# Earlier, finer-grained prefetch, statistics and normalisation of the next image pair in a hand-synchronised convolution and patch-spectrum pipeline

A Trainium2 kernel in raw Bass, reviewed for correctness before it was run.

## The reference

~~~python
import numpy as np
import jax
import jax.numpy as jnp
def _softmax(x, axis=-1):
    return jax.nn.softmax(x, axis=axis)
def _gelu(x):
    return jax.nn.gelu(x, approximate=True)
def _silu(x):
    return jax.nn.silu(x)
def _sigmoid(x):
    return jax.nn.sigmoid(x)
def _layernorm(x, axis=-1, eps=1e-5):
    m = jnp.mean(x, axis=axis, keepdims=True)
    v = jnp.var(x, axis=axis, keepdims=True)
    return (x - m) / jnp.sqrt(v + eps)
def _scatter_add(tgt, idx, src, axis=0):
    return tgt.at[idx].add(src)
def _segment_sum(src, seg, n):
    return jax.ops.segment_sum(src, seg, n)
kernel_name = 'mk_conv_preact_d2_conv_nchw64_3ab5a7'
def setup_inputs(seed: int = 0):
    np.random.seed(seed)
    _w = jnp.asarray
    def _rec_inputs():
        import jax
        import jax.numpy as jnp
        _gk = jax.random.key(seed)
        x = -0.0002091 + 1 * jax.random.normal(jax.random.fold_in(_gk, 1), (32, 64, 112, 112), jnp.float32)
        return x
    x = _rec_inputs()
    def _L0_conv_setup():
        import jax, jax.numpy as jnp
        import numpy as np
        STRIDE = 1
        PADDING = 1
        key = jax.random.key(seed)
        k1, k2 = jax.random.split(key)
        inp = jax.random.normal(k1, (32, 64, 112, 112), dtype=jnp.float32)
        fan_out = 64 * 3 * 3
        weight = jax.random.normal(k2, (64, 64, 3, 3), dtype=jnp.float32) * jnp.sqrt(2.0 / fan_out)
        alpha = jnp.ones((64, 1, 1, 1), dtype=jnp.float32)
        return {'input': inp, 'weight': weight, 'alpha': alpha}
    _L0_conv_all = _L0_conv_setup()
    _L0_conv_in = {k: v for k, v in _L0_conv_all.items() if k in ('weight', 'alpha', )}
    del _L0_conv_all
    def _L1_conv_setup():
        import jax, jax.numpy as jnp
        from jax import lax
        import numpy as np
        B, DIM, HF, H, W, P = (4, 64, 128, 256, 256, 8)
        key = jax.random.key(seed)
        k0, k1, k2, k3, k4 = jax.random.split(key, 5)
        C2 = 2 * HF
        x = jax.random.normal(k0, (B, DIM, H, W), dtype=jnp.float32)
        w_in = jax.random.normal(k1, (C2, DIM), dtype=jnp.float32) * 0.05
        w_dw = jax.random.normal(k2, (C2, 1, 3, 3), dtype=jnp.float32) * 0.1
        fft_filt = 1.0 + 0.1 * jax.random.normal(k3, (C2, 1, 1, P, P // 2 + 1), dtype=jnp.float32)
        w_out = jax.random.normal(k4, (DIM, HF), dtype=jnp.float32) * 0.05
        return {'x': x, 'w_in': w_in, 'w_dw': w_dw, 'fft_filt': fft_filt, 'w_out': w_out}
    _L1_conv_all = _L1_conv_setup()
    _L1_conv_in = {k: v for k, v in _L1_conv_all.items() if k in ('w_in', 'w_dw', 'fft_filt', 'w_out', )}
    del _L1_conv_all
    return {
        "x": x,
        "L0_conv_weight": _L0_conv_in["weight"],
        "L0_conv_alpha": _L0_conv_in["alpha"],
        "L1_conv_w_in": _L1_conv_in["w_in"],
        "L1_conv_w_dw": _L1_conv_in["w_dw"],
        "L1_conv_fft_filt": _L1_conv_in["fft_filt"],
        "L1_conv_w_out": _L1_conv_in["w_out"],
    }
def reference(x, L0_conv_weight, L0_conv_alpha, L1_conv_w_in, L1_conv_w_dw, L1_conv_fft_filt, L1_conv_w_out):
    import jax
    import jax.numpy as jnp
    def _L0_conv_ref(input, weight, alpha):
        import jax, jax.numpy as jnp
        import numpy as np
        STRIDE = 1
        PADDING = 1
        sign = jnp.where(weight >= 0, 1.0, -1.0).astype(weight.dtype)
        binary_weight = sign * alpha
        bw = jax.lax.stop_gradient(binary_weight - weight) + weight
        out = jax.lax.conv_general_dilated(input, bw, window_strides=(STRIDE, STRIDE), padding=((PADDING, PADDING), (PADDING, PADDING)), dimension_numbers=('NCHW', 'OIHW', 'NCHW'))
        return out
    def _L1_conv_ref(x, w_in, w_dw, fft_filt, w_out):
        import jax, jax.numpy as jnp
        from jax import lax
        import numpy as np
        B, DIM, HF, H, W, P = (4, 64, 128, 256, 256, 8)
        h = jnp.einsum('oc,bchw->bohw', w_in, x)
        b, c, hh, ww = h.shape
        hp = h.reshape(b, c, hh // P, P, ww // P, P).transpose(0, 1, 2, 4, 3, 5)
        f = jnp.fft.rfft2(hp.astype(jnp.float32)) * fft_filt
        hp = jnp.fft.irfft2(f, s=(P, P))
        h = hp.transpose(0, 1, 2, 4, 3, 5).reshape(b, c, hh, ww)
        h = lax.conv_general_dilated(h, w_dw, (1, 1), 'SAME', feature_group_count=c, dimension_numbers=('NCHW', 'OIHW', 'NCHW'))
        x1, x2 = jnp.split(h, 2, axis=1)
        g = jax.nn.gelu(x1, approximate=False) * x2
        return jnp.einsum('oc,bchw->bohw', w_out, g)
    def _gn(v, G=32, eps=1e-5):
        B_, C_, H_, W_ = v.shape
        g = v.reshape(B_, G, C_ // G, H_, W_)
        m = jnp.mean(g, axis=(2, 3, 4), keepdims=True)
        s = jnp.var(g, axis=(2, 3, 4), keepdims=True)
        return ((g - m) / jnp.sqrt(s + eps)).reshape(v.shape)
    def _ln_c(v, eps=1e-6):
        m = jnp.mean(v, axis=1, keepdims=True)
        s = jnp.var(v, axis=1, keepdims=True)
        return (v - m) / jnp.sqrt(s + eps)
    def _ln_t(v, eps=1e-5):
        m = jnp.mean(v, axis=-1, keepdims=True)
        s = jnp.var(v, axis=-1, keepdims=True)
        return (v - m) / jnp.sqrt(s + eps)
    def _to_tokens(v):
        B_, C_, H_, W_ = v.shape
        return v.reshape(B_, C_, H_ * W_).transpose(0, 2, 1)
    def _from_tokens(t, like):
        B_, C_, H_, W_ = like.shape
        return t.transpose(0, 2, 1).reshape(B_, C_, H_, W_)
    x = x + _L0_conv_ref(_gn(x), L0_conv_weight, L0_conv_alpha)
    x = x + _L1_conv_ref(_gn(x), L1_conv_w_in, L1_conv_w_dw, L1_conv_fft_filt, L1_conv_w_out)
    return x
_drawn_inputs = setup_inputs
def setup_inputs(seed=0):
    import zlib
    import numpy as np
    out = dict(_drawn_inputs(seed))
    spreads = {'L0_conv_alpha': (1.0, 0.2)}
    factors = {'L1_conv_w_in': 8.0, 'L1_conv_w_dw': 8.0, 'L1_conv_fft_filt': 8.0, 'L1_conv_w_out': 8.0}
    for name, (base, spread) in spreads.items():
        noise = np.random.default_rng([zlib.crc32(name.encode()), seed]).standard_normal(out[name].shape)
        drawn = base * np.exp(spread * noise) if base else spread * noise
        out[name] = jnp.asarray(drawn.astype(out[name].dtype))
    for name, factor in factors.items():
        out[name] = (out[name] * factor).astype(out[name].dtype)
    return out
~~~

## The kernel before

This version passed the check below.

Parts that the change does not touch are left out, as marked.

~~~python
import numpy as np
import concourse.bass as bass
from concourse import mybir
from contextlib import ExitStack
F32 = mybir.dt.float32
F16 = mybir.dt.float16
ACT = mybir.ActivationFunctionType
ALU = mybir.AluOpType
P = 8
C = 64
C2 = 256
HC = 128
ROWS = P
BW = 2 * P
BPX = P * BW
GN_EPS = 1e-5
EXT = P + 2
NODES = 11
POINTS = NODES * NODES
CENTRE_FIRST = [(0, 0), (0, -1), (0, 1), (-1, 0), (-1, -1), (-1, 1), (1, 0), (1, -1), (1, 1)]
def patch_basis():
    r, s = np.meshgrid(np.arange(P), np.arange(P), indexing="ij")
    columns, picks = [], []
    for k2 in range(P // 2 + 1):
        edge = k2 in (0, P // 2)
        for k1 in range(P // 2 + 1 if edge else P):
            angle = 2 * np.pi * (k1 * r + k2 * s) / P
            mirror = (-k1) % P if edge else k1
            for wave in (np.cos(angle), np.sin(angle)):
                norm = np.sqrt((wave ** 2).sum())
                if norm > 1e-6:
                    columns.append((wave / norm).reshape(-1))
                    picks.append((k1 * (P // 2 + 1) + k2, mirror * (P // 2 + 1) + k2))
    basis = np.stack(columns, axis=1)
    assert basis.shape == (P * P, P * P) and np.allclose(basis.T @ basis, np.eye(P * P))
    return basis, picks
def toom_cook():
# ... lines 38 to 45 left out
    wanted = np.zeros((P * 3, EXT))
    for k, (i, j) in enumerate((i, j) for i in range(P) for j in range(3)):
        wanted[k, i + j] = 1
    back = np.linalg.lstsq(products, wanted, rcond=None)[0].T
    least = np.array([np.abs(column[np.abs(column) > 1e-9]).min() for column in back.T])
    short = np.round(back / least * 4) / 4
    assert np.allclose(short * least, back, atol=1e-9)
    size = 2.0 ** np.round(np.log2(np.abs(short).max(axis=0)))
    norm = np.sqrt((samples_at ** 2).sum(axis=1))
    return samples_at / norm[:, None], taps_at * (least * size * norm)[:, None], 2 * short / size
def shape_constants():
    basis, picks = patch_basis()
    px = [(r * BW + patch * P + s) for patch in range(2) for r in range(P) for s in range(P)]
    forward = np.zeros((BPX, BPX))
    pick = np.zeros((P * (P // 2 + 1), BPX))
    for patch in range(2):
        at = px[patch * P * P:(patch + 1) * P * P]
        forward[np.ix_(at, range(patch * P * P, (patch + 1) * P * P))] = basis
        for f, (a, b) in enumerate(picks):
            pick[a, patch * P * P + f] += 0.5
            pick[b, patch * P * P + f] += 0.5
    samples_at, taps_at, back = toom_cook()
    nodes = np.zeros((P * P, 128))
    nodes[:, :POINTS] = basis.T @ np.kron(samples_at, samples_at).T
    taps = np.zeros((9, 128))
    flipped = np.kron(taps_at, taps_at).reshape(POINTS, 3, 3)[:, ::-1, ::-1].reshape(POINTS, 9) / 4
    taps[:, :POINTS] = flipped.T
    ext = np.zeros((128, EXT * EXT))
    ext[:POINTS] = np.kron(back, back).T
    assert np.array_equal(ext.astype(np.float16), ext)
    pair = np.kron(np.eye(HC // 2), np.full((2, 2), 0.5))
    return {"forward": forward, "pick": pick, "pair": pair, "apart": np.eye(HC) - pair, "identity": np.eye(HC),
            "nodes": np.concatenate([nodes, nodes]), "taps": taps, "ext": ext}
def build(nc, x, conv_w, alpha, w_in, w_dw, filt, w_out, forward, pick, pair, apart, identity, nodes, taps, ext, out):
    B, _, H, W = x.shape
    PAIRS = B // 2
    STRIPS = H // ROWS
    NBLK = W // BW
    NPX = ROWS * W
    HALF_ROWS = ROWS // 2
    TILE = HALF_ROWS * W
    PITCH = W + 2
    RING_STRIPS = 4
    RING = RING_STRIPS * ROWS
    NF = P * (P // 2 + 1)
    IMGS = 2
    YB = 3
    YC = PITCH // YB
    CARRY = YB * 2 * YC
    HALF_W = W // 2
    WIN = EXT - 1
    assert B % 4 == 0 and STRIPS == 14 and NBLK == 7 and YB * YC == PITCH
    MID, UP, OUT = 1, 2, 3
    LOADS = [(0, 0, 5), (0, 5, 10), (3, 10, STRIPS)]
    STAT_STEPS = {1: range(0, 3), 2: range(3, 7), 3: range(7, 10), 4: range(10, STRIPS)}
    GROUPX_STEP = 5
    NORM_STEPS = {6: (0, 1, 2), 7: (3, 4), 8: (5, 6), 9: (7, 8), 10: (9, 10), 11: (11, 12), 12: (13,)}
    CONV_FROM, CONV_TO = 6, 12
    GROUP1_STEP = 13
    GROUPS = [(0, 2), (2, 4), (4, 6), (6, 7)]
    HF_ORDER = (0, 3, 2, 1)
    VA_ORDER = (3, 0, 2, 1)
    VB_ORDER = (0, 3, 2, 1)
    V_BUF = [{3: 0, 0: 1, 2: 0, 1: 1}, {0: 2, 3: 2, 2: 0, 1: 1}]
    xp = x.rearrange("(n b) c h w -> n (b c) h w", b=IMGS)
    outp = out.rearrange("(n b) c h w -> n (b c) h w", b=IMGS)
    ctx = ExitStack()
    with ctx:
        def sb(name, shape, dt=F32):
            return ctx.enter_context(nc.sbuf_tensor(name, shape, dt))
        def sem(name):
            return ctx.enter_context(nc.semaphore(name))
        c_fwd = sb("c_fwd", [BPX, BPX])
        c_pair = sb("c_pair", [128, 128])
        c_apart = sb("c_apart", [128, 128])
        c_id = sb("c_id", [128, 128])
        c_nodes = sb("c_nodes", [128, 128])
        c_ext = sb("c_ext", [128, EXT, EXT], F16)
        alpha_sb = sb("alpha_sb", [128, 1])
        win_sb = sb("win_sb", [128, C2])
        wout_sb = sb("wout_sb", [HC, C])
        csign = sb("csign", [128, 9, C], F16)
        mult = sb("mult", [BPX, C2])
        smul = sb("smul", [128, C2])
        X = [sb("Xa", [128, H, W]), sb("Xb", [128, H, W])]
        S_hi = sb("S_hi", [128, RING, PITCH], F16)
        S_lo = sb("S_lo", [128, RING, PITCH], F16)
        n32 = sb("n32", [128, 2, ROWS, W])
        xn = sb("xn", [128, NBLK, ROWS, BW])
        xT = sb("xT", [BPX, NBLK, 128])
        xf = sb("xf", [128, NBLK, BPX])
        hf = sb("hf", [BPX, IMGS, NBLK, C2])
        v32 = sb("v32", [128, 3, 2, 2, C2])
        v_hi = sb("v_hi", [128, IMGS, 2, NBLK, C2], F16)
        v_lo = sb("v_lo", [128, IMGS, 2, NBLK, C2], F16)
        carry = sb("carry", [HC, IMGS, 2, YB, 2, YC])
        gel = sb("gel", [HC, YB, WIN, YC])
        g = sb("g", [HC, IMGS, WIN, PITCH])
        bn = sb("bn", [128, 2 * STRIPS, 6])
        agg_wait = sb("agg_wait", [128, 1])
        mvx = sb("mvx", [128, 2])
        groupx = sb("groupx", [128, 3])
        varx = sb("varx", [128, 1])
        vex = sb("vex", [128, 1])
        rstdx = sb("rstdx", [128, 1])
# ... lines 151 to 165 left out
        PS = ctx.enter_context(nc.psum_tensor("PS", [128, 8, 512], F32))
        BANK_P, BANK_Q, BANK_Z = 0, 2, 7
        Y = PS[:, 4:4 + YB, 0:EXT * YC].rearrange("p b (r c) -> p b r c", c=YC)
        Z = PS[:, BANK_Z, :]
# ... lines 170 to 172 left out
        dma_conv = sem("dma_conv")
        dma_x = [sem(f"dma_x{part}") for part in range(len(LOADS))]
        dma_out = sem("dma_out")
        pool_zero = sem("pool_zero")
# ... lines 177 to 201 left out
        pe_mult = sem("pe_mult")
        pe_smul = sem("pe_smul")
        pe_grpx = sem("pe_grpx")
        pe_grp1 = sem("pe_grp1")
        pe_conv = sem("pe_conv")
        pe_xT = sem("pe_xT")
        pe_xf = sem("pe_xf")
        pe_hf = sem("pe_hf")
        pe_v = [sem("pe_vA"), sem("pe_vB")]
        pe_y = sem("pe_y")
        pe_out = sem("pe_out")
        N_CONST = 15
        N_CONV = 4
        N_ZERO = 3
        def item(b, t, lag, prev, front):
            if t >= lag:
                return (b, t - lag, 0) if front else None
            return (b - 1, t - lag + STRIPS, 1) if prev else None
        def win_rows(s):
            return (1 if s == 0 else 0), (WIN if s == STRIPS - 1 else WIN - 1)
        Y_PAIR = 4 * (STRIPS - 1) + 2
        C_PAIR = 2 * (STRIPS - 1)
        def y_base(b, s, img):
            return b * Y_PAIR + 4 * s + img * (2 if s < STRIPS - 1 else 1)
        def y_free(b, s, img):
            return y_base(b, s, img) + (2 if s < STRIPS - 1 else 1)
        def c_count(b, s, img):
            return b * C_PAIR + 2 * (s - 1) + img + 1
        def conv_strips(t):
            return (2 * (t - CONV_FROM), 2 * (t - CONV_FROM) + 1) if CONV_FROM <= t <= CONV_TO else ()
        block = ctx.enter_context(nc.Block())
        @block.sync
        def _(sp):
            def load_x(n, par, part):
                rows = slice(LOADS[part][1] * ROWS, LOADS[part][2] * ROWS)
                sp.dma_start(X[par][:, rows, :].rearrange("p a b -> p (a b)"),
                             xp[n, :, rows, :].rearrange("c a b -> c (a b)")).then_inc(dma_x[part], 16)
            for part in range(len(LOADS)):
                load_x(0, 0, part)
            for r in range(IMGS):
                sp.dma_start(craw[r * C:(r + 1) * C], conv_w.rearrange("c t o -> c (t o)")).then_inc(dma_conv, 16)
                sp.dma_start(alpha_sb[r * C:(r + 1) * C], alpha).then_inc(dma_conv, 16)
            for dst, src in ((c_fwd[:], forward), (c_pick, pick), (c_pair[:], pair), (c_apart[:], apart), (c_id[:], identity),
                             (c_nodes[:], nodes), (c_taps, taps), (ext32, ext), (filt_sb, filt), (wdw_sb, w_dw),
                             (wout_sb[:], w_out), (win_sb[0:C], w_in), (win_sb[C:128], w_in)):
                sp.dma_start(dst, src).then_inc(dma_const, 16)
            def image(n, par, prev, front, more):
                for t in range(STRIPS if front else OUT):
                    if more and t == LOADS[0][0]:
                        if prev:
                            sp.wait_ge(dma_out, 16 * (n * STRIPS - OUT))
                        load_x(n + 1, 1 - par, 0)
                        load_x(n + 1, 1 - par, 1)
                    if more and t == LOADS[2][0]:
                        if prev:
                            sp.wait_ge(dma_out, 16 * (n * STRIPS))
                        load_x(n + 1, 1 - par, 2)
                    if strip := item(n, t, OUT, prev, front):
                        bb, s, back = strip
                        r0, r1 = win_rows(s)
                        rows = slice(s * ROWS - 1 + r0, s * ROWS - 1 + r1)
                        sp.wait_ge(dve_out, 2 * (bb * STRIPS + s) + 2)
                        sp.dma_start(outp[bb, :, rows, :].rearrange("c a b -> c (a b)"),
                                     X[(par + back) % 2][:, rows, :].rearrange("p a b -> p (a b)")).then_inc(dma_out, 16)
            image(0, 0, False, True, True)
            with sp.Fori(0, (PAIRS - 2) // 2) as two:
                image(sp.snap(two * 2 + 1), 1, True, True, True)
                image(sp.snap(two * 2 + 2), 0, True, True, True)
            image(PAIRS - 1, 1, True, True, False)
            image(PAIRS, 0, True, False, False)
            sp.wait_ge(dma_out, 16 * PAIRS * STRIPS)
        @block.gpsimd
        def _(pool):
            nc.gpsimd.memset(S_hi[:], 0.0).then_inc(pool_zero, 1)
            nc.gpsimd.memset(S_lo[:], 0.0).then_inc(pool_zero, 1)
            nc.gpsimd.memset(m_half[:], -0.5).then_inc(pool_zero, 1)
            pool.wait_ge(pool_zero, N_ZERO)
            def rstd_x(n):
                pool.wait_ge(dve_grpx, n * 4 + 3)
                nc.gpsimd.tensor_tensor(rstdx[:], vex[:], m_half[:], ALU.pow).then_inc(pool_rstdx, 1)
            def rstd_1(n):
                pool.wait_ge(dve_grp1, n * 4 + 3)
                nc.gpsimd.tensor_tensor(rstd1[:], ve1[:], m_half[:], ALU.pow).then_inc(pool_rstd1, 1)
            def low_strip(n, j):
                row = j % RING_STRIPS * ROWS
                pool.wait_ge(act_shi, n * STRIPS + j + 1)
                nc.gpsimd.tensor_tensor(S_lo[:, row:row + ROWS, 1:1 + W], n32[:, j % 2],
                                        S_hi[:, row:row + ROWS, 1:1 + W], ALU.subtract).then_inc(pool_slo, 1)
            def low_nodes(b, s, img, grp):
                k0, k1 = GROUPS[grp]
                at = (VA_ORDER, VB_ORDER)[img].index(grp)
                pool.wait_ge(act_vhi[img], 4 * (b * STRIPS + s) + at + 1)
                nc.gpsimd.tensor_tensor(v_lo[:, img, :, k0:k1, :], v32[:, V_BUF[img][grp], :, 0:k1 - k0, :],
                                        v_hi[:, img, :, k0:k1, :], ALU.subtract).then_inc(pool_vlo[img], 1)
            def image(n, par, prev, front, more):
                for t in range(STRIPS if front else OUT):
                    mid = item(n, t, MID, prev, front)
                    norm = NORM_STEPS.get(t, ()) if more else ()
                    if mid:
                        low_nodes(mid[0], mid[1], 0, 3)
                    for j in norm[:-1]:
                        low_strip(n + 1, j)
                    if mid:
                        low_nodes(mid[0], mid[1], 0, 0)
                        low_nodes(mid[0], mid[1], 0, 2)
                    if more and t == GROUPX_STEP:
                        rstd_x(n + 1)
                    if more and t == GROUP1_STEP:
                        rstd_1(n + 1)
                    if mid:
                        low_nodes(mid[0], mid[1], 1, 0)
                        low_nodes(mid[0], mid[1], 0, 1)
                    for j in norm[-1:]:
                        low_strip(n + 1, j)
                    if mid:
                        low_nodes(mid[0], mid[1], 1, 3)
                        low_nodes(mid[0], mid[1], 1, 2)
                        low_nodes(mid[0], mid[1], 1, 1)
            rstd_x(0)
            for j in range(STRIPS):
                low_strip(0, j)
            rstd_1(0)
            image(0, 0, False, True, True)
            with pool.Fori(0, (PAIRS - 2) // 2) as two:
                image(pool.snap(two * 2 + 1), 1, True, True, True)
                image(pool.snap(two * 2 + 2), 0, True, True, True)
            image(PAIRS - 1, 1, True, True, False)
            image(PAIRS, 0, True, False, False)
        @block.scalar
        def _(act):
            def normalise_strip(n, par, j, first):
                row = j % RING_STRIPS * ROWS
                if j == 0:
                    act.wait_ge(dve_grpx, n * 4 + 4)
                if j >= 2 or not first:
                    act.wait_ge(pool_slo, n * STRIPS + j - 1 if j >= 2 else n * STRIPS)
                src = X[par][:, j * ROWS:(j + 1) * ROWS, :]
                nc.scalar.activation(n32[:, j % 2], src, ACT.Identity, bias=nbx[:], scale=rstdx[:])
                if j >= RING_STRIPS:
                    act.wait_ge(pe_conv, n * STRIPS + j - RING_STRIPS + 2)
                elif j == 0 and not first:
                    act.wait_ge(pe_conv, n * STRIPS)
                nc.scalar.activation(S_hi[:, row:row + ROWS, 1:1 + W], src, ACT.Identity, bias=nbx[:],
                                     scale=rstdx[:]).then_inc(act_shi, 1)
            def normalise_patches(n, par, s, any_before):
                if s == 0:
                    act.wait_ge(dve_grp1, n * 4 + 4)
                if any_before:
                    act.wait_ge(pe_xT, n * STRIPS + s)
                nc.scalar.activation(xn[:].rearrange("p k r c -> p r k c"),
                                     X[par][:, s * ROWS:(s + 1) * ROWS, :].rearrange("p r (k c) -> p r k c", c=BW),
                                     ACT.Identity, bias=nb1[:], scale=rstd1[:]).then_inc(act_xn, 1)
            def pixels(n, s):
                act.wait_ge(pe_xT, n * STRIPS + s + 1)
                nc.scalar.activation(xT[:].rearrange("p k c -> p (k c)"), flat(BANK_P, NBLK * 128), ACT.Copy).then_inc(act_xT, 1)
            def spectrum(n, s):
                act.wait_ge(pe_xf, n * STRIPS + s + 1)
                nc.scalar.activation(xf[:].rearrange("p k f -> p (k f)"), flat(BANK_P, NBLK * BPX), ACT.Copy).then_inc(act_xf, 1)
            def high_nodes(b, s, img, grp):
                k0, k1 = GROUPS[grp]
                at = (VA_ORDER, VB_ORDER)[img].index(grp)
                i = b * STRIPS + s
                act.wait_ge(dve_v[img], 4 * i + at + 1)
                if at == 0 and not (isinstance(i, int) and i == 0):
                    act.wait_ge(pe_y, 4 * i - 2 + 2 * img)
                nc.scalar.activation(v_hi[:, img, :, k0:k1, :], v32[:, V_BUF[img][grp], :, 0:k1 - k0, :],
                                     ACT.Copy).then_inc(act_vhi[img], 1)
            def gelu(b, s, img):
                i = b * STRIPS + s
                r0, r1 = win_rows(s)
                if s:
                    act.wait_ge(dve_c0, c_count(b, s, img))
                else:
                    act.wait_ge(pe_y, 4 * i + 2 * img + 1)
                if img:
                    act.wait_ge(dve_y1, y_base(b, s, 0) + 1)
                elif s:
                    act.wait_ge(dve_y1, y_base(b, s - 1, 1) + 1)
                elif not (isinstance(b, int) and b == 0):
                    act.wait_ge(dve_y1, y_base(b - 1, STRIPS - 1, 1) + 1)
                nc.scalar.activation(gel[:, :, r0:r1, :], Y[:, :, r0:r1, :], ACT.Gelu).then_inc(act_y0, 1)
            def keep0(b, s, img):
                if s < STRIPS - 1:
                    nc.scalar.activation(carry[:, img, 0], Y[:, :, P:EXT, :], ACT.Copy).then_inc(act_y0, 1)
            def image(n, par, prev, front, more):
                for t in range(STRIPS if front else OUT):
                    mid = item(n, t, MID, prev, front)
                    up = item(n, t, UP, prev, front)
                    norm = NORM_STEPS.get(t, ()) if more else ()
                    if up:
                        gelu(up[0], up[1], 0)
                    if front:
                        pixels(n, t)
                    if up:
                        keep0(up[0], up[1], 0)
                    for j in norm[:-1]:
                        normalise_strip(n + 1, 1 - par, j, False)
                    if mid:
                        high_nodes(mid[0], mid[1], 0, 3)
                        high_nodes(mid[0], mid[1], 0, 0)
                    if up:
                        gelu(up[0], up[1], 1)
                        keep0(up[0], up[1], 1)
                    if mid:
                        high_nodes(mid[0], mid[1], 0, 2)
                        high_nodes(mid[0], mid[1], 1, 0)
                    if front:
                        spectrum(n, t)
                    if mid:
                        high_nodes(mid[0], mid[1], 0, 1)
                    if front and t < STRIPS - 1:
                        normalise_patches(n, par, t + 1, True)
                    elif front and more:
                        normalise_patches(n + 1, 1 - par, 0, True)
                    for j in norm[-1:]:
                        normalise_strip(n + 1, 1 - par, j, False)
                    if mid:
                        high_nodes(mid[0], mid[1], 1, 3)
                        high_nodes(mid[0], mid[1], 1, 2)
                        high_nodes(mid[0], mid[1], 1, 1)
            act.wait_ge(pool_zero, N_ZERO)
            for j in range(STRIPS):
                normalise_strip(0, 0, j, True)
            normalise_patches(0, 0, 0, False)
            image(0, 0, False, True, True)
            with act.Fori(0, (PAIRS - 2) // 2) as two:
                image(act.snap(two * 2 + 1), 1, True, True, True)
                image(act.snap(two * 2 + 2), 0, True, True, True)
            image(PAIRS - 1, 1, True, True, False)
            image(PAIRS, 0, True, False, False)
        @block.vector
        def _(dve):
            def stats_x(n, par, j):
                for part, (_, first, _) in enumerate(LOADS):
                    if j == first:
                        dve.wait_ge(dma_x[part], n * 16 + 16)
                for k in range(2):
                    rows = slice(j * ROWS + k * HALF_ROWS, j * ROWS + (k + 1) * HALF_ROWS)
                    nc.vector.bn_stats(bn[:, 2 * j + k, :], X[par][:, rows, :].rearrange("p a b -> p (a b)")).then_inc(dve_bnx, 1)
            def channels_x(n):
                dve.wait_ge(dve_bnx, n * 2 * STRIPS + 2 * STRIPS)
                nc.vector.memset(agg_wait[:], 0.0)
                nc.vector.bn_aggr(mvx[:], bn[:].rearrange("p a b -> p (a b)")).then_inc(dve_aggx, 1)
            def groups_x(n):
                dve.wait_ge(pe_grpx, n + 1)
                nc.vector.tensor_copy(groupx[:], Z[:, 0:3]).then_inc(dve_grpx, 1)
                dve.wait_ge(dve_grpx, n * 4 + 1)
                nc.vector.scalar_tensor_tensor(out=varx[:], in0=groupx[:, 2:3], scalar=groupx[:, 2:3],
                                               in1=groupx[:, 1:2], op0=ALU.mult, op1=ALU.add).then_inc(dve_grpx, 1)
                dve.wait_ge(dve_grpx, n * 4 + 2)
                nc.vector.tensor_scalar(vex[:], varx[:], 0.0, GN_EPS, ALU.max, ALU.add).then_inc(dve_grpx, 1)
            def shift_x(n):
                dve.wait_ge(pool_rstdx, n + 1)
                nc.vector.scalar_tensor_tensor(out=nbx[:], in0=groupx[:, 0:1], scalar=-1.0, in1=rstdx[:],
                                               op0=ALU.mult, op1=ALU.mult).then_inc(dve_grpx, 1)
            def channels_1(n):
                dve.wait_ge(dve_bn1, n * 2 * STRIPS + 2 * STRIPS)
                nc.vector.memset(agg_wait[:], 0.0)
                nc.vector.bn_aggr(mv1[:], bn[:].rearrange("p a b -> p (a b)")).then_inc(dve_agg1, 1)
            def groups_1(n):
                dve.wait_ge(pe_grp1, n + 1)
                nc.vector.tensor_copy(group1[:], Z[:, 0:3]).then_inc(dve_grp1, 1)
                dve.wait_ge(dve_grp1, n * 4 + 1)
                nc.vector.scalar_tensor_tensor(out=var1[:], in0=group1[:, 2:3], scalar=group1[:, 2:3],
# ... lines 466 to 508 left out
            def gated(b, s, img):
# ... lines 510 to 515 left out
                if s:
                    dve.wait_ge(pe_out, 2 * (b * STRIPS + s))
                    dve.wait_ge(dve_c1, c_count(b, s, img))
                elif not (isinstance(b, int) and b == 0):
                    dve.wait_ge(pe_out, 2 * (b * STRIPS + s))
                nc.vector.tensor_tensor(g[:, img, r0:r1, :].rearrange("p r (b c) -> p b r c", c=YC), Y[:, :, r0:r1, :],
# ... lines 522 to 524 left out
            def residual(b, par, s, q):
# ... lines 526 to 528 left out
                nc.vector.tensor_tensor(at, Z[:, 0:(r1 - r0) * HALF_W].rearrange("p (r c) -> p r c", c=HALF_W), at,
                                        ALU.add).then_inc(dve_out, 1)
            def image(n, par, prev, front, more):
                for t in range(STRIPS if front else OUT):
                    mid = item(n, t, MID, prev, front)
                    up = item(n, t, UP, prev, front)
                    done = item(n, t, OUT, prev, front)
                    if mid:
                        b, s, _ = mid
                        i = b * STRIPS + s
                        before = not (isinstance(i, int) and i == 0)
                        filtered(b, s, 0, BANK_P)
                    if up:
                        carried0(up[0], up[1], 0)
                    if done:
                        residual(done[0], (par + done[2]) % 2, done[1], 0)
                    if more and t == GROUPX_STEP:
                        groups_x(n + 1)
                    if more and t == GROUP1_STEP:
                        groups_1(n + 1)
                    if mid:
                        filtered(b, s, 3, BANK_Q)
                        filtered(b, s, 2, BANK_Q)
                        weighted(b, s, 0, 3, BANK_P, (pool_vlo[1], 4 * i - 1) if before else None)
                    if up:
                        gated(up[0], up[1], 0)
                    if mid:
                        weighted(b, s, 0, 0, BANK_P, (pool_vlo[1], 4 * i) if before else None)
                        weighted(b, s, 1, 0, BANK_Q, (pool_vlo[1], 4 * i - 2) if before else None)
                    if up:
                        carried0(up[0], up[1], 1)
# ... lines 560 to 565 left out
                    if up:
                        gated(up[0], up[1], 1)
                    if more and t == GROUPX_STEP:
                        shift_x(n + 1)
                    if more and t == GROUP1_STEP:
                        shift_1(n + 1)
                    if mid:
# ... lines 573 to 575 left out
                        weighted(b, s, 1, 1, BANK_Q, (pool_vlo[0], 4 * i + 4))
                    if more:
                        for j in STAT_STEPS.get(t, ()):
                            stats_x(n + 1, 1 - par, j)
                        if t in STAT_STEPS and STRIPS - 1 in STAT_STEPS[t]:
                            channels_x(n + 1)
                        for c, j in enumerate(conv_strips(t)):
                            convolved(n + 1, 1 - par, j, (BANK_P, BANK_Q)[c])
                            stats_1(n + 1, 1 - par, j)
# ... lines 585 to 606 left out
            shift_1(0)
            image(0, 0, False, True, True)
            with dve.Fori(0, (PAIRS - 2) // 2) as two:
                image(dve.snap(two * 2 + 1), 1, True, True, True)
                image(dve.snap(two * 2 + 2), 0, True, True, True)
            image(PAIRS - 1, 1, True, True, False)
            image(PAIRS, 0, True, False, False)
        @block.tensor
        def _(pe):
# ... lines 616 to 624 left out
            def convolution(n, j, bank, bank_free):
                pe.wait_ge(pool_slo, n * STRIPS + min(j + 2, STRIPS))
                if bank_free:
                    pe.wait_ge(*bank_free)
                nc.tensor.matmul(PS[0:C, bank, 0:1], csign[:, 0, :], S_hi[:, 0, 0:1], start=True, stop=True, skip_group_check=True)
                for k, (dy, dx) in enumerate(CENTRE_FIRST):
                    tap = (dy + 1) * 3 + dx + 1
                    for part, S in enumerate((S_hi, S_lo)):
                        for r, c in ((0, 0), (1, 1), (0, 1), (1, 0)):
                            first = j * ROWS + c * HALF_ROWS
                            rows = [i for i in range(HALF_ROWS) if 0 <= first + i + dy < H]
                            at = (first + rows[0] + dy) % RING
                            cut = min(len(rows), RING - at)
                            for i0, m, row in ((rows[0], cut, at), (rows[0] + cut, len(rows) - cut, 0)):
                                if m > 0:
                                    last = nc.tensor.matmul(
                                        PS[c * C:(c + 1) * C, bank + r, i0 * W:(i0 + m) * W], csign[r * C:(r + 1) * C, tap, :],
                                        S[r * C:(r + 1) * C, row:row + m, 1 + dx:1 + dx + W], start=k == 0 and part == 0,
                                        stop=k == 8 and part == 1, skip_group_check=True)
                last.then_inc(pe_conv, 1)
            def transposed(n, s):
# ... lines 646 to 672 left out
            def interpolated(b, s, img, half):
# ... lines 674 to 678 left out
                for patch in range(2 * NBLK):
                    for v in (v_hi, v_lo):
                        col = patch * P
                        while col < patch * P + EXT:
                            b0 = col // YC
                            end = min(patch * P + EXT, (b0 + 1) * YC)
                            last = nc.tensor.matmul(
                                Y[:, b0, :, col - b0 * YC:end - b0 * YC], v[:, img, patch % 2, patch // 2, half * HC:(half + 1) * HC],
                                c_ext[:, :, col - patch * P:end - patch * P], start=b0 not in opened,
                                stop=patch == 2 * NBLK - 1 and v is v_lo, skip_group_check=True)
                            opened.add(b0)
                            col = end
                last.then_inc(pe_y, 1)
            def projected(b, s, q):
# ... lines 693 to 698 left out
                last.then_inc(pe_out, 1)
            def image(n, par, prev, front, more):
                for t in range(STRIPS if front else OUT):
                    mid = item(n, t, MID, prev, front)
                    up = item(n, t, UP, prev, front)
                    done = item(n, t, OUT, prev, front)
                    conv_before = more and CONV_FROM < t <= CONV_TO + 1
                    if mid:
                        b, s, _ = mid
                        i = b * STRIPS + s
                        before = not (isinstance(i, int) and i == 0)
                    if up:
                        ub, us, _ = up
                    if done:
                        ob, os, _ = done
                        oi = ob * STRIPS + os
                        if not (isinstance(oi, int) and oi == 0):
                            pe.wait_ge(dve_out, 2 * oi)
                        projected(ob, os, 0)
# ... lines 718 to 723 left out
                    if up:
                        if us:
                            pe.wait_ge(dve_y1, y_free(ub, us - 1, 1))
                        elif not (isinstance(ub, int) and ub == 0):
                            pe.wait_ge(dve_y1, y_free(ub - 1, STRIPS - 1, 1))
                        interpolated(ub, us, 0, 0)
# ... lines 730 to 735 left out
                    if front:
                        if mid:
                            pe.wait_ge(dve_hf, 4 * i + 1)
                        transposed(n, t)
                    if more and t in (GROUPX_STEP, GROUP1_STEP):
                        pe.wait_ge(dve_out, 2 * oi + 1)
                        if t == GROUPX_STEP:
                            groups_x(n + 1)
                        else:
                            groups_1(n + 1)
                    if done:
                        pe.wait_ge(dve_out, 2 * oi + 1)
                        if more and t == GROUPX_STEP:
                            pe.wait_ge(dve_grpx, (n + 1) * 4 + 1)
                        if more and t == GROUP1_STEP:
                            pe.wait_ge(dve_grp1, (n + 1) * 4 + 1)
                        projected(ob, os, 1)
# ... lines 753 to 783 left out
                    if mid:
# ... lines 785 to 790 left out
                        evaluated(b, s, 1, 1, BANK_Q)
                    if more:
                        for c, j in enumerate(conv_strips(t)):
                            convolution(n + 1, j, (BANK_P, BANK_Q)[c], (dve_v[1], 4 * i + 3 + c))
            pe.wait_ge(dma_const, 16 * (N_CONST - 2))
# ... lines 796 to 799 left out
            for j in range(STRIPS):
                convolution(0, j, (BANK_P, BANK_Q)[j % 2], (dve_conv, j - 1) if j >= 2 else None)
            pe.wait_ge(dve_grpx, 1)
            groups_1(0)
            image(0, 0, False, True, True)
            with pe.Fori(0, (PAIRS - 2) // 2) as two:
                image(pe.snap(two * 2 + 1), 1, True, True, True)
                image(pe.snap(two * 2 + 2), 0, True, True, True)
            image(PAIRS - 1, 1, True, True, False)
            image(PAIRS, 0, True, False, False)
def kernel(x, L0_conv_weight, L0_conv_alpha, L1_conv_w_in, L1_conv_w_dw, L1_conv_fft_filt, L1_conv_w_out):
    import concourse.bacc as bacc
    from concourse.bass_utils import run_bass_kernel_spmd
    nc = bacc.Bacc("TRN2", target_bir_lowering=False, num_devices=1)
    nc.disable_value_cache = True
    arrays = {
# ... lines 816 to 825 left out
    aps = {name: nc.dram_tensor(f"in_{name}", a.shape, F32, kind="ExternalInput").ap() for name, a in arrays.items()}
    out = nc.dram_tensor("out_x", arrays["x"].shape, F32, kind="ExternalOutput").ap()
# ... lines 828 to 831 left out
~~~

## The change

The next pair's load is split into four parts, so that strip 10 can be fetched one step into the current pair rather than waiting for the previous pair to leave completely. Its group-norm statistics then start at step 0 and spread more evenly up to step 4. Normalisation becomes one strip per slot: strip 0 moves to the late slot of step 5, right after the group statistics arrive, and strip 13 moves to the early slot of step 12. This removes the crowding of three strips in step 6 and gives the last convolutions their input sooner.

~~~diff
--- before.py
+++ after.py
@@ -95,12 +95,13 @@
     HALF_W = W // 2
     WIN = EXT - 1
     assert B % 4 == 0 and STRIPS == 14 and NBLK == 7 and YB * YC == PITCH
     MID, UP, OUT = 1, 2, 3
-    LOADS = [(0, 0, 5), (0, 5, 10), (3, 10, STRIPS)]
-    STAT_STEPS = {1: range(0, 3), 2: range(3, 7), 3: range(7, 10), 4: range(10, STRIPS)}
+    LOADS = [(0, 0, 5), (0, 5, 10), (1, 10, 11), (3, 11, STRIPS)]
+    STAT_STEPS = {0: range(0, 3), 1: range(3, 6), 2: range(6, 8), 3: range(8, 11), 4: range(11, STRIPS)}
     GROUPX_STEP = 5
-    NORM_STEPS = {6: (0, 1, 2), 7: (3, 4), 8: (5, 6), 9: (7, 8), 10: (9, 10), 11: (11, 12), 12: (13,)}
+    NORM_FIRST = {6: 1, 7: 3, 8: 5, 9: 7, 10: 9, 11: 11, 12: 13}
+    NORM_LAST = {5: 0, 6: 2, 7: 4, 8: 6, 9: 8, 10: 10, 11: 12}
     CONV_FROM, CONV_TO = 6, 12
     GROUP1_STEP = 13
     GROUPS = [(0, 2), (2, 4), (4, 6), (6, 7)]
     HF_ORDER = (0, 3, 2, 1)
@@ -246,17 +247,13 @@
                              (wout_sb[:], w_out), (win_sb[0:C], w_in), (win_sb[C:128], w_in)):
                 sp.dma_start(dst, src).then_inc(dma_const, 16)
             def image(n, par, prev, front, more):
                 for t in range(STRIPS if front else OUT):
-                    if more and t == LOADS[0][0]:
-                        if prev:
-                            sp.wait_ge(dma_out, 16 * (n * STRIPS - OUT))
-                        load_x(n + 1, 1 - par, 0)
-                        load_x(n + 1, 1 - par, 1)
-                    if more and t == LOADS[2][0]:
-                        if prev:
-                            sp.wait_ge(dma_out, 16 * (n * STRIPS))
-                        load_x(n + 1, 1 - par, 2)
+                    for part, (step, _, _) in enumerate(LOADS):
+                        if more and t == step:
+                            if prev:
+                                sp.wait_ge(dma_out, 16 * (n * STRIPS - OUT + min(step, OUT)))
+                            load_x(n + 1, 1 - par, part)
                     if strip := item(n, t, OUT, prev, front):
                         bb, s, back = strip
                         r0, r1 = win_rows(s)
                         rows = slice(s * ROWS - 1 + r0, s * ROWS - 1 + r1)
@@ -295,13 +292,12 @@
                                         v_hi[:, img, :, k0:k1, :], ALU.subtract).then_inc(pool_vlo[img], 1)
             def image(n, par, prev, front, more):
                 for t in range(STRIPS if front else OUT):
                     mid = item(n, t, MID, prev, front)
-                    norm = NORM_STEPS.get(t, ()) if more else ()
                     if mid:
                         low_nodes(mid[0], mid[1], 0, 3)
-                    for j in norm[:-1]:
-                        low_strip(n + 1, j)
+                    if more and t in NORM_FIRST:
+                        low_strip(n + 1, NORM_FIRST[t])
                     if mid:
                         low_nodes(mid[0], mid[1], 0, 0)
                         low_nodes(mid[0], mid[1], 0, 2)
                     if more and t == GROUPX_STEP:
@@ -310,10 +306,10 @@
                         rstd_1(n + 1)
                     if mid:
                         low_nodes(mid[0], mid[1], 1, 0)
                         low_nodes(mid[0], mid[1], 0, 1)
-                    for j in norm[-1:]:
-                        low_strip(n + 1, j)
+                    if more and t in NORM_LAST:
+                        low_strip(n + 1, NORM_LAST[t])
                     if mid:
                         low_nodes(mid[0], mid[1], 1, 3)
                         low_nodes(mid[0], mid[1], 1, 2)
                         low_nodes(mid[0], mid[1], 1, 1)
@@ -386,17 +382,16 @@
             def image(n, par, prev, front, more):
                 for t in range(STRIPS if front else OUT):
                     mid = item(n, t, MID, prev, front)
                     up = item(n, t, UP, prev, front)
-                    norm = NORM_STEPS.get(t, ()) if more else ()
                     if up:
                         gelu(up[0], up[1], 0)
                     if front:
                         pixels(n, t)
                     if up:
                         keep0(up[0], up[1], 0)
-                    for j in norm[:-1]:
-                        normalise_strip(n + 1, 1 - par, j, False)
+                    if more and t in NORM_FIRST:
+                        normalise_strip(n + 1, 1 - par, NORM_FIRST[t], False)
                     if mid:
                         high_nodes(mid[0], mid[1], 0, 3)
                         high_nodes(mid[0], mid[1], 0, 0)
                     if up:
@@ -412,10 +407,10 @@
                     if front and t < STRIPS - 1:
                         normalise_patches(n, par, t + 1, True)
                     elif front and more:
                         normalise_patches(n + 1, 1 - par, 0, True)
-                    for j in norm[-1:]:
-                        normalise_strip(n + 1, 1 - par, j, False)
+                    if more and t in NORM_LAST:
+                        normalise_strip(n + 1, 1 - par, NORM_LAST[t], False)
                     if mid:
                         high_nodes(mid[0], mid[1], 1, 3)
                         high_nodes(mid[0], mid[1], 1, 2)
                         high_nodes(mid[0], mid[1], 1, 1)
~~~

## The check

The check is the build for the chip, then a run in the instruction-level simulator with its race detector on. The run must end, and the outputs must be finite and agree with the reference within bounds. The ways it can end:

A. it passes
B. a data race: two accesses to the same memory (SBUF, PSUM or DRAM) that nothing orders, a PSUM bank conflict among them
C. a semaphore race: a wait that different increments can meet, or an increment or clear that is not ordered with a wait and can change what the wait sees
D. deadlock or hang: instructions wait on each other for ever, whether the build finds the cycle, the simulator stops, or the run times out
E. NaN or inf turns up in an output or on the way
F. wrong values: finite, but they differ from the reference by more than the check allows
G. a read of memory that was never written or still holds another tile's data, or an access out of bounds
H. the build refuses the kernel: no space, an operand or instruction that the hardware rules do not allow, or a check of the builder such as low-precision accumulation
I. the chip stops the program with an error

## The review, before the run

**X reuse by the new loads.** Output strip s covers rows 8s−1 to 8s+6, and strip 13 runs to row 111. The SP wait is `16 * (n * STRIPS - OUT + min(step, OUT))`.
- Step 0 waits for 14n−3 outputs, so strip 10 of pair n−1 (through row 86) has left. The loads write rows 0–79. Safe.
- Step 1 waits for 14n−2, so strip 11 (rows 87–94) has left. The load writes rows 80–87, and row 87 belongs to strip 11. The count is exactly enough.
- Step 3 waits for 14n, then rows 88–111 are loaded. Safe.

Residuals for strips 12 and 13 touch only rows 95 and up, so they do not meet the step 1 load. ACT's earlier `normalise_patches` reads precede those residuals through the pipeline. With `prev` false, X[1] has no earlier user.

**Shared `dma_out`.** The Trainium skill's DMA page warns that two DMAs in flight on one semaphore can meet a wait early. Here each wait equals everything issued so far. At step 1 SP has issued strip 11 but not strip 12, because the load loop precedes the output of its step. No later increment can stand in.

**`dma_x`.** The list is sized by `len(LOADS)`, so there are four semaphores, each raised by 16 once per pair. `stats_x` waits at j = 0, 5, 10 and 11, which are the four part starts. Load steps 0, 0, 1, 3 precede or match statistic steps 0, 1, 3, 4. The loads depend only on residuals from earlier DVE steps, so no cycle arises.

**`bn` shared by both norms.** Statistics of the following pair now overwrite it at step 0 instead of step 1. The last reader is `bn_aggr` in `channels_1`. It feeds PE, and DVE waits `pe_grp1` in `groups_1` at step 13, before that step 0. The prologue also ends with `shift_1(0)` before `image(0, ...)`. `channels_x` still fires once, at step 4, with all 28 records.

**Strip order.** ACT and Pool both run 0 (5 late), 1 (6 early), 2 (6 late), and so on to 12 (11 late), 13 (12 early). All 14 strips appear once, so the `act_shi` and `pool_slo` counts keep their meaning.

**Step 5, the place that deserves least trust.** ACT now blocks in strip 0 on `dve_grpx` reaching its fourth increment, while DVE issues `shift_x` in the same step.
- `shift_x` needs Pool's `rstd_x`. That follows low nodes A3, A0 and A2, whose high halves ACT has already issued.
- The second `gated` needs `gelu(…, 1)`, also earlier on ACT.
- ACT's remaining work after the block is B3, B2 and B1. By `V_BUF`, the slots DVE still fills in this step are freed by B0, A2 and A1, all ahead of the new slot on ACT and Pool.
- Pool's `low_strip(0)` comes after `rstd_x` and after low nodes B0 and A1.

No cycle is found. Some DVE and PE lines are not visible, which leaves a small doubt.

**Ring and `n32`.** Strip 0 waits for all earlier `pe_conv` and `pool_slo` counts, which covers strips 1–3 as well. Strip 13 overwrites strip 9 and waits for 11 convolutions of its pair, that is 0–10. Convolution 10 is the last reader of strip 9, and it ends PE step 11. It needs only low strips through 11 and step 11's B2 nodes. `n32[:, j % 2]` is guarded by the low strip j−2.

**Statistics operands.** `nbx` and `rstdx` are rewritten only after `pe_grpx`. PE reaches that after convolution 13, which waited for low strip 13.

**Build and numerics.** The visible uses of `NORM_STEPS` and `norm` are replaced. Shapes remain whole strips, the arithmetic is unchanged, and only one semaphore is added.

Chances: A 90%, B 3%, C 1%, D 3%, E 0.5%, F 1%, G 0.5%, H 0.7%, I 0.3%.

Forecast: A

## The result

The version passed the check. It also gave the right result on a Trainium2 chip.

## An earlier try

An earlier version of this change failed with a semaphore race:

~~~text
SemaphoreRace: SP (I-56073) waits for semaphore $106 dma_out >= 96, which can be met by SP (I-78) (incremented it to 16), SP (I-80) (incremented it to 32), SP (I-82) (incremented it to 48), SP (I-84) (incremented it to 64), SP (I-86) (incremented it to 80), SP (I-88) (incremented it to 96) and also by SP (I-88) (incremented it to 96), SP (I-90) (incremented it to 112), SP (I-92) (incremented it to 128), SP (I-94) (incremented it to 144), SP (I-96) (incremented it to 160), SP (I-98) (incremented it to 176): on hardware the wait may pass after either.
~~~

From that version to this one:

~~~diff
--- before.py
+++ after.py
@@ -242,22 +242,22 @@
             for r in range(IMGS):
                 sp.dma_start(craw[r * C:(r + 1) * C], conv_w.rearrange("c t o -> c (t o)")).then_inc(dma_conv, 16)
                 sp.dma_start(alpha_sb[r * C:(r + 1) * C], alpha).then_inc(dma_conv, 16)
             for dst, src in ((c_fwd[:], forward), (c_pick, pick), (c_pair[:], pair), (c_apart[:], apart), (c_id[:], identity),
                              (c_nodes[:], nodes), (c_taps, taps), (ext32, ext), (filt_sb, filt), (wdw_sb, w_dw),
                              (wout_sb[:], w_out), (win_sb[0:C], w_in), (win_sb[C:128], w_in)):
                 sp.dma_start(dst, src).then_inc(dma_const, 16)
             def image(n, par, prev, front, more):
                 for t in range(STRIPS if front else OUT):
-                    for part, (step, _, last) in enumerate(LOADS):
+                    for part, (step, _, _) in enumerate(LOADS):
                         if more and t == step:
                             if prev:
-                                sp.wait_ge(dma_out, 16 * ((n - 1) * STRIPS + min(last + 1, STRIPS)))
+                                sp.wait_ge(dma_out, 16 * (n * STRIPS - OUT + min(step, OUT)))
                             load_x(n + 1, 1 - par, part)
                     if strip := item(n, t, OUT, prev, front):
                         bb, s, back = strip
                         r0, r1 = win_rows(s)
                         rows = slice(s * ROWS - 1 + r0, s * ROWS - 1 + r1)
                         sp.wait_ge(dve_out, 2 * (bb * STRIPS + s) + 2)
                         sp.dma_start(outp[bb, :, rows, :].rearrange("c a b -> c (a b)"),
                                      X[(par + back) % 2][:, rows, :].rearrange("p a b -> p (a b)")).then_inc(dma_out, 16)
             image(0, 0, False, True, True)
~~~

## Which parts matter

Each of these was run through the same check:

- the change without its part at lines 250 to 258 (from `if more and t == LOADS[0][0]:`) of the kernel before: deadlocked ("DeadlockException: Deadlock detected! / simulate(): machine quiescent with 26 timeline(s) still parked — deadlock: /   core 0 I-1001: parked on DeviceAcquire { device: Engine { engine: Pool, component: WAIT_STAGE }, role: OTHER, parts: DeviceParts { mask: 65535, mode: 0 } }")

## Why

**Output counts against the new loads.** The riskiest line is `sp.wait_ge(dma_out, 16 * (n * STRIPS - OUT + min(step, OUT)))`. It must show that the old rows have left, and only one set of increments may be able to meet it.

In code order the load loop stands before the output of its own step. With `prev`, steps 0, 1 and 2 send strips 11, 12 and 13 of pair n−1. SP has therefore issued 14n−3 outputs before the load at step 0, 14n−2 at step 1 and 14n at step 3. The three waits name exactly these counts. All issued outputs must land, and no later one exists yet.

The rows fit too. The load at step 1 writes rows 80–87. Strip 11, which starts at row 87, is the last one counted.

**What the earlier try decides.** It waited for `16 * ((n - 1) * STRIPS + min(last + 1, STRIPS))`. For n = 1 and part 0 this is 16 · 6 = 96. Six strips reach row 46, and the load needs rows 0–39, so the rows were right.

By then SP had issued strips 0 to 10, which is eleven outputs, up to 176. The message lists exactly these eleven increments and says the wait "may pass after either". The Trainium skill's page "DMA: Bandwidth & Descriptors" gives the mechanism. Each DMA raises its semaphore engine by engine, so early completions of later DMAs can fill the count. A count that asked for less was thus the faulty one.

**Every part needs its load.** The run without the new loop deadlocked. The old code loads only parts 0, 1 and 2 of later pairs. In `image(0, ...)` at step 4, `stats_x` for j = 11 waits for `dma_x[3]` to reach 32. The prologue gave 16, and nothing afterwards gives more.

Reading shows a second block, which that run need not have reached. `LOADS[2][0]` is now 1, so SP would wait at step 1 for 14n outputs. The last two of those are sent by SP itself, later in code order at steps 1 and 2. The printed message names no semaphore, so which wait stopped the machine is a reading of the code.

**Strip 0 in the late slot of step 5.** ACT waits there for the fourth `dve_grpx`, raised by DVE's `shift_x`. That waits for Pool's `rstd_x`, which stands after low nodes A3, A0 and A2. ACT issues the high halves of all three before the late slot, and the second `gelu` as well. Pool's own `low_strip` for strip 0 stands after `rstd_x`.

The early slot would have broken this. Pool would wait on `act_shi` for strip 0 ahead of its own `rstd_x`, and ACT would wait for what follows from `rstd_x` (not run).

**Ring reuse.** Strip 13 overwrites strip 9 after 11 convolutions, 0 to 10; convolution 10 is the last reader of strip 9. It now sits in the early slot of step 12. Earlier in that step on ACT, `pixels` waits for a transpose that PE issues at step 12, after step 11's convolutions, so the wait adds no cycle.

**Not settled.** The normalisation and statistics schedules were not run apart from each other. Several DVE and PE lines are left out, so the reuse of `bn` at step 0 rests partly on the pass itself.

## On a chip

This version also gave the right result on a Trainium2 chip. A simulator pass alone leaves open whether real DMA timing keeps to the order; the skill page "DMA: Bandwidth & Descriptors" says a partial count does not tell which bytes have landed, and the code avoids partial counts of `dma_out` in these waits. How many chip runs or timings were tried is not shown.

## The review in hindsight

The forecast was right. The deciding step was "Here each wait equals everything issued so far", backed by the remark that the load loop precedes the output of its step. That is exactly the property the earlier try lacked, when it waited for six of eleven issued outputs.

The review also noted that `dma_x` is sized by `len(LOADS)` and that its waits begin at j = 0, 5, 10 and 11. It also counted each semaphore as raised once per pair, which the run with the part left out lost for the fourth.

Two small points remain. The review named step 5 as the place of least trust, while both failing variants differ from this version only in SP's load loop. It also said that convolution 10 "ends PE step 11", although `conv_strips(11)` gives 10 and then 11. The conclusion does not depend on that.

## What to carry to other kernels

When a prefetch is moved earlier and guarded by a count of DMA completions, compare the awaited count with the number of DMAs already issued on that semaphore. A wait for fewer can be met by increments of later DMAs, even when the rows it needs are computed correctly. When a load is split into more parts, check that every part is issued again for each later round, and that no wait names a transfer its own engine issues further down.
